# A change to a kernel

A Trainium2 kernel in raw Bass. Each change is traced through the code before it is run; then its result is given, and at the end why.

## The inputs

From the reference program:

~~~python
kernel_name = 'mk_adaln_attn_ffn_d1_seqx_r4_b869f1'
~~~

The reference program's inputs, by name, type and shape:

~~~text
x: float32 [32, 64, 256]
cond_256: float32 [32, 64]
L0_cond_rms_w: float32 [256]
L0_cond_wg_W: float32 [256, 8]
L0_cond_wg_b: float32 [8]
L0_cond_gg_W: float32 [64, 8]
L0_cond_gg_b: float32 [8]
L0_cond_W1: float32 [8, 256, 512]
L0_cond_b1: float32 [8, 512]
L0_cond_W2: float32 [8, 512, 512]
L0_cond_b2: float32 [8, 512]
L0_cond_W3: float32 [8, 512, 256]
L0_cond_b3: float32 [8, 256]
L0_attn_Wq: float32 [256, 1024]
L0_attn_bq: float32 [1024]
L0_attn_Wk: float32 [256, 1024]
L0_attn_bk: float32 [1024]
L0_attn_Wv: float32 [256, 1024]
L0_attn_bv: float32 [1024]
L0_attn_Wo: float32 [1024, 256]
L0_attn_bo: float32 [256]
L0_cond2_Wqkv: float32 [768, 256]
L0_cond2_bqkv: float32 [768]
L0_cond2_Wout: float32 [256, 256]
L0_cond2_bout: float32 [256]
L0_cond2_Wc1: float32 [256, 320]
L0_cond2_bc1: float32 [256]
L0_cond2_Wc2: float32 [16, 256]
L0_cond2_bc2: float32 [16]
L0_cond2_We1: float32 [256, 64]
L0_cond2_be1: float32 [256]
L0_cond2_We2: float32 [256, 256]
L0_cond2_be2: float32 [256]
L0_cond2_ln_g: float32 [256]
L0_cond2_ln_b: float32 [256]
L0_ffn_weight: float32 [256, 256]
L0_ffn_bias: float32 [256]
L0_ffn_delta_w: float32 [256, 8]
L0_ffn_delta_act: float32 [1]
~~~

## The kernel

This version passes the check below. Parts that the changes do not touch are left out, as marked.

~~~python
from contextlib import ExitStack
import numpy as np
import concourse.bass as bass
from concourse import mybir
F32 = mybir.dt.float32
BF16 = mybir.dt.bfloat16
F16 = mybir.dt.float16
I32 = mybir.dt.int32
ALU = mybir.AluOpType
ACT = mybir.ActivationFunctionType
X = mybir.AxisListType.X
P = 128
BATCH, SEQ, HID, COND = 32, 64, 256, 64
TOK = BATCH * SEQ
TT = TOK // P
KH = HID // P
EXP, MID, TOPK = 8, 512, 2
KM = MID // P
UNIT = 64
UNITS = P // UNIT
FULL = 33
# ... lines 22 to 24 left out
MIXED = -(-max(units_left(small) for small in range(EXP + 1)) // UNITS)
HOST = -(-(TOPK * TOK - EXP * UNIT) // P)
SLOT_TILES = FULL + MIXED
# ... lines 28 to 35 left out
PAIR = 2 * D2
HALF = H1 // 2
GATE_PAD = 32
BLK = 32
NBLK = HID // BLK
# ... lines 41 to 44 left out
XG = 4
# ... lines 46 to 51 left out
HALF_ROWS = dict(bv=HALF * D1, bv2=HALF * D2)
SETUP_ROWS = dict(be2=HID, ln_g=HID, ln_b=HID)
AUG = dict(cond=BATCH, gg=EXP, wc1=HID, we1=HID)
AUG_K = COND + 2
def offsets(fields):
    out, at = {}, 0
# ... lines 58 to 63 left out
def exists(t, n):
    return not isinstance(t, int) or 0 <= t < n
# ... lines 66 to 71 left out
def mixed(p):
    return FIRST_MIXED <= p <= LAST_MIXED
# ... lines 74 to 84 left out
    def __init__(self, engine, sem, base=0):
        self.engine, self.sem, self.base, self.n = engine, sem, base, 0
# ... lines 87 to 95 left out
def build(nc, t_in, out):
    ctx = ExitStack()
    with ctx:
        sb = lambda name, shape, dt=F32: ctx.enter_context(nc.sbuf_tensor(name, shape, dt))
        sem = lambda name: ctx.enter_context(nc.semaphore(name))
# ... lines 101 to 103 left out
        arena = sb("arena", [P, EXP * 4096])
# ... lines 105 to 112 left out
        half_off, half_n = offsets(HALF_ROWS)
        half_rows = sb("half_rows", [P, half_n])
        aug_off, aug_n = offsets(AUG)
        b3 = sb("b3", [P, EXP * HID])
        wffn = sb("wffn", [P, KH, PARTS, HID], BF16)
        ident = sb("ident", [P, P])
        before = sb("before", [P, P], BF16)
# ... lines 120 to 132 left out
        h1_t = [sb(f"h1_t{n}", [P, KM, P]) for n in range(2)]
        h2_t = [sb(f"h2_t{n}", [P, KM, P]) for n in range(2)]
        w1_now = sb("w1_now", [P, KH, MID])
        w2_now = sb("w2_now", [P, KM, MID])
# ... lines 137 to 139 left out
        half_row = lambda name: half_rows[:, half_off[name][0]:half_off[name][1]]
        W1_AT, W2_AT, W3_AT, E_SIZE = 0, KH * MID, KH * MID + KM * MID, 4096
        class Region:
            def __init__(self, buffer, at, end):
                self.buffer, self.at, self.end = buffer, at, end
            def __call__(self, *shape, parts=P):
                n = int(np.prod(shape))
                assert self.at + n <= self.end
                ap = self.buffer[0:parts, self.at:self.at + n]
                self.at += n
                if len(shape) == 2:
                    ap = ap.rearrange("p (a b) -> p a b", b=shape[1])
                if len(shape) == 3:
                    ap = ap.rearrange("p (a b c) -> p a b c", b=shape[1], c=shape[2])
                return ap
        SETUP_FROM = 3
        r = Region(arena, SETUP_FROM * E_SIZE, EXP * E_SIZE)
        aug = r(aug_n, parts=AUG_K)
        part = lambda name, k: aug[0:k, aug_off[name][0]:aug_off[name][1]]
        x_t = r(KH, TOK)
# ... lines 160 to 167 stand in the diff
        best = [r(TT), r(TT)]
        first = r(TT)
        iota_m8 = r(TT, EXP)
# ... lines 171 to 180 left out
        half = lambda n: r(n).bitcast(F16)
        lo_f, hi_f, ids_h = half(N2), half(N2), half(N2)
        iota_lo, iota_hi, iota_id = r(P, 2), r(SLOT_TILES, 2), r(TOPK, TT)
        iota_lo_h, iota_hi_h = half(P), half(SLOT_TILES)
        pairs = lambda ap, n: ap.rearrange("p (m n two) -> p m n two", n=n, two=2)
        lo_hot = pairs(half(N2 * P), P)
        hi_hot = pairs(half(N2 * SLOT_TILES), SLOT_TILES)
        hi_ids = pairs(half(N2 * SLOT_TILES), SLOT_TILES)
        r = Region(l1_weights, 0, 4 * L1_SIZE)
        set_off, set_n = offsets(SETUP_ROWS)
        setup_rows = r(set_n)
        we2 = r(KH, HID)
        f_hid = r(KH, BATCH)
        f_a, f_b = (r(HID, parts=BATCH) for _ in range(2))
        f_s = r(8, parts=BATCH)
        f_t = r(KH, BATCH)
        fa, fa_max = r(SEQ, parts=BATCH), r(4, parts=BATCH)
        w_raw, w_delta = r(KH, HID), r(KH, NBLK)
# ... lines 199 to 248 left out
        ps = ctx.enter_context(nc.psum_tensor("ps", [P, 8, 512], F32))
        bank = lambda b, n=512, parts=P: ps[0:parts, b, 0:n]
# ... lines 251 to 255 left out
        heads = lambda bank_: bank_.rearrange("p (h k) -> p h k", k=SEQ)
        xt_loaded = [sem(f"xt_loaded{k}") for k in range(KH)]
        small_loaded = sem("small_loaded")
# ... lines 259 to 264 stand in the diff
        dve_step = sem("dve_step")
        gate_ps = sem("gate_ps")
        var_set = sem("var_set")
# ... lines 268 to 272 left out
        experts_set = sem("experts_set")
# ... lines 274 to 292 left out
        arena_free = sem("arena_free")
        field_loaded = sem("field_loaded")
        x_gathered = [sem(f"x_gathered{n}") for n in range(XG)]
# ... lines 296 to 356 left out
        aug_loaded = sem("aug_loaded")
        b3_loaded = sem("b3_loaded")
        gatew_set = sem("gatew_set")
# ... lines 360 to 366 stand in the diff
        ids_ps = sem("ids_ps")
        ids_set = sem("ids_set")
# ... lines 369 to 376 left out
        h2r_set = sem("h2r_set")
        h1r_turned = sem("h1r_turned")
# ... lines 379 to 412 stand in the diff
            for dst, name in ((wq, "wq"), (wk, "wk"), (wv, "wv"), (wo, "wo")):
                sp.dma_start(dst[:, :, :], t_in[name].rearrange("(k p) n -> p k n", p=P)).then_inc(w1_loaded, 16)
            sp.wait_ge(w1_set, SLOT_TILES)
            for dst, name in ((wq2, "wq2"), (wk2, "wk2"), (wv2, "wv2"), (wc1, "wc1"), (wout2, "wout2")):
                sp.dma_start(dst, t_in[name].rearrange("(k p) n -> p k n", p=P)).then_inc(l2w_loaded, 16)
            sp.dma_start(x_in, t_in["x"][0:P, :]).then_inc(x_tile, 16)
            sp.wait_ge(w2_set, SLOT_TILES)
            sp.dma_start(field_t.rearrange("p t q -> p (t q)"),
                         fa_out.rearrange("(o b) q -> o (b q)", o=1).to_broadcast([P, BATCH * SEQ])).then_inc(field_loaded, 16)
            for t in range(TT + 2):
                if exists(t - 2, TT):
                    sp.wait_ge(fin_set, t - 1)
                    sp.dma_start(out[(t - 2) * P:(t - 1) * P, :], fin).then_inc(stored, 16)
                if exists(t + 1, TT):
                    sp.wait_ge(x1_set, t + 1)
                    sp.dma_start(x_in, t_in["x"][(t + 1) * P:(t + 2) * P, :]).then_inc(x_tile, 16)
            sp.wait_ge(stored, 16 * TT)
        @block.gpsimd
        def _(pool):
            pool.memset(ident[:, :], 0.0).then_inc(ident_set, 1)
# ... lines 433 to 435 left out
            for table, pattern, cm in ((iota_m8, [[0, TT], [1, EXP]], 0), (tile_start, [[P, FULL]], 0),
                                       (iota_lo, [[1, P], [0, 2]], 0), (iota_hi, [[1, SLOT_TILES], [0, 2]], 0),
# ... lines 438 to 441 left out
            pool.affine_select(out=ident[:, :], in_=ident[:, :], compare_op=ALU.not_equal, fill=1.0, base=0,
# ... lines 443 to 446 left out
            for half in range(2):
                if half:
                    pool.wait_ge(mask_set, 1)
# ... lines 450 to 460 stand in the diff
            for j in range(SLOT_TILES):
                if j >= XG:
                    pool.wait_ge(xt_ps, j - XG + 1)
                pool.indirect_dma_start(
                    out=xg[j % XG][:, :], out_offset=None, in_=t_in["x"],
                    in_offset=bass.IndirectOffsetOnAxis(ap=slot_tok[:, slot_tile(j):slot_tile(j) + 1], axis=0)).then_inc(x_gathered[j % XG], 16)
                if mixed(j - 2):
# ... lines 468 to 474 left out
                    pool.indirect_dma_start(
                        out=b1_rows[n % BIAS_BUFS], out_offset=None, in_=t_in["b1"],
                        in_offset=bass.IndirectOffsetOnAxis(ap=row_expert[:, n:n + 1], axis=0)).then_inc(b1_gathered[n % BIAS_BUFS], 16)
                if mixed(j - 4):
# ... lines 479 to 481 left out
                    pool.indirect_dma_start(
                        out=b2_rows[n % BIAS_BUFS], out_offset=None, in_=t_in["b2"],
                        in_offset=bass.IndirectOffsetOnAxis(ap=row_expert[:, n:n + 1], axis=0)).then_inc(b2_gathered[n % BIAS_BUFS], 16)
            pool.wait_ge(w1_set, SLOT_TILES)
            for t in range(TT):
                if t == 0:
                    pool.wait_ge(y_stored, 16 * (LAST_MIXED + 1))
                else:
                    pool.wait_ge(m_set, t)
                    pool.wait_ge(y_stored, 16 * SLOT_TILES)
                for c in range(TOPK):
                    pool.indirect_dma_start(
                        out=yg[:, c, :], out_offset=None, in_=expert_out if t else expert_out[0:(LAST_MIXED + 1) * P, :],
                        in_offset=bass.IndirectOffsetOnAxis(ap=slot_of[:, c, t:t + 1], axis=0)).then_inc(y_gathered, 16)
                if t == 0:
                    pool.wait_ge(w2_set, SLOT_TILES)
                    pool.memset(v2, 0.0).then_inc(v2_zeroed, 1)
        @block.tensor
        def _(pe):
            mm = pe.matmul
            def keep_busy(n):
# ... lines 503 to 515 stand in the diff
                for g in range(4):
                    mm(ps[g * GATE_PAD:(g + 1) * GATE_PAD, 0, :], gate_w[:, k, :], x_t[:, k, g * 512:(g + 1) * 512],
                       start=k == 0, stop=False, tile_position=(0, g * GATE_PAD))
                pe.wait_ge(squared, k + 1)
                pe.wait_ge(squared_rest, k + 1)
                for g in range(4):
# ... lines 522 to 533 stand in the diff
            for k in range(KH):
                last = mm(ps[:, 4, (KH + k) * BATCH:(KH + k + 1) * BATCH], part("wc1", AUG_K)[:, k * P:(k + 1) * P],
                          part("cond", AUG_K), start=True, stop=True)
            last.then_inc(fhid_ps, 1)
            pe.wait_ge(masks_set, 1)
            mm(bank(2, TT * EXP), before[:, :], maskb[:, :], start=True, stop=True)
            mm(bank(3, TT * EXP), ones[:, :], maskb[:, :], start=True, stop=True).then_inc(rank_ps, 1)
            for m in range(N2):
                if m % (N2 // 2) == 0:
                    pe.wait_ge(hot_set, m // (N2 // 2) + 1)
                for two in range(2):
                    last = mm(bank(0, SLOT_TILES), lo_hot[:, m, :, two], hi_ids[:, m, :, two],
                              start=m + two == 0, stop=m + two == N2)
            last.then_inc(ids_ps, 1)
            pe.wait_ge(small_loaded, 16 * SMALL)
            pe.wait_ge(fhid_set, 1)
            pe.wait_ge(hidcond_set, 1)
            for k in range(KH):
                last = mm(ps[0:BATCH, 7, 0:HID], f_hid[:, k, :], we2[:, k, :], start=k == 0, stop=k == KH - 1)
            last.then_inc(fp_ps, 1)
            keep_busy(64)
            pe.wait_ge(experts_set, 1)
            flat = arena[:, :]
            def turn_x(j):
                pe.wait_ge(x_gathered[j % XG], 16 * (j // XG + 1))
# ... lines 559 to 591 left out
            def layer2(j):
# ... lines 593 to 607 left out
                for m in range(KM):
                    for k in range(KM):
                        last = mm(ps[:, 2, m * P:(m + 1) * P], w2_now[:, k, m * P:(m + 1) * P], h1_t[j % 2][:, k, :],
                                  start=k == 0, stop=k == KM - 1)
                last.then_inc(l2_ps, 1)
            def turn_h2(j):
# ... lines 614 to 616 left out
                for m in range(KM):
                    last = pe.transpose(ps[:, 3, m * P:(m + 1) * P], h2_rows[:, m * P:(m + 1) * P], ident[:, :])
                last.then_inc(h2r_turned, 1)
            def layer3(j):
                if mixed(j):
# ... lines 622 to 624 left out
                    for k in range(KM):
                        for g in range(UNITS):
                            part_ = slice(g * UNIT, (g + 1) * UNIT)
                            last = mm(ps[part_, 4, 0:HID], h2_t[j % 2][:, k, part_], w3_now[g][:, k, :],
                                      start=k == 0, stop=k == KM - 1, tile_position=(0, g * UNIT))
                    last.then_inc(y_ps, 1)
                    return
                n, tile = nth(j), slot_tile(j)
                if j == EXP:
# ... lines 634 to 640 stand in the diff
                for k in range(KM):
                    last = mm(bank(4, HID), h2_t[j % 2][:, k, :], flat[:, bass.ds(at + k * HID, HID)], start=k == 0, stop=k == KM - 1)
                last.then_inc(y_ps, 1)
            def expert_step(j):
                if exists(j + 1, SLOT_TILES):
                    layer1(j + 1)
                if exists(j + 2, SLOT_TILES):
                    turn_x(j + 2)
                if mixed(j - 1):
                    turn_h2(j - 1)
                if exists(j, SLOT_TILES):
                    layer2(j)
                if mixed(j + 1):
                    turn_h1(j + 1)
                if exists(j - 1, SLOT_TILES):
                    layer3(j - 1)
            def side_stage(j):
                if j == 1:
                    pe.wait_ge(fp_set, 1)
                    for k in range(KH):
                        last = pe.transpose(ps[:, 6, k * BATCH:(k + 1) * BATCH], f_a[:, k * P:(k + 1) * P],
                                            ident[0:BATCH, 0:BATCH])
                    last.then_inc(ft_ps, 1)
                if j == 2:
                    pe.wait_ge(ft_set, 1)
                    pe_tab = col("pe").rearrange("p (k n) -> p k n", k=KH)
                    for k in range(KH):
                        last = mm(ps[0:BATCH, 7, 0:SEQ], f_t[:, k, :], pe_tab[:, k, :], start=k == 0, stop=k == KH - 1)
# ... lines 669 to 683 left out
            def l1_turn_m(t):
# ... lines 685 to 689 left out
                elif t == 0:
                    pe.wait_ge(h1t_set, SLOT_TILES)
# ... lines 692 to 713 left out
            def l1_v(t, s):
# ... lines 715 to 720 left out
                for k in range(KH):
                    for r in range(2):
                        last = mm(ps[r * SEQ:(r + 1) * SEQ, value_bank(t, s), :], m_t[:, k, s * SEQ:(s + 1) * SEQ],
                                  wv[:, k, r * 512:(r + 1) * 512], start=k == 0, stop=k == KH - 1,
                                  tile_position=(0, r * SEQ))
# ... lines 726 to 757 left out
            def l1_context(t):
# ... lines 759 to 762 left out
                for cm in range(4):
                    for s, q in halves():
                        for r in range(2):
                            rows_ = slice(r * SEQ, (r + 1) * SEQ)
                            for g in range(2):
                                at, h = cm * P + s * SEQ, 2 * cm + g
# ... lines 769 to 815 left out
            def l2_v(t):
# ... lines 817 to 819 left out
                for s, q in halves():
                    for k in range(KH):
                        for r in range(2):
                            last = mm(ps[r * SEQ:(r + 1) * SEQ, 6, s * P:(s + 1) * P], x1_t[:, k, q],
                                      wv2[:, k, r * P:(r + 1) * P], start=k == 0, stop=k == KH - 1,
                                      tile_position=(0, r * SEQ))
                last.then_inc(v2_ps, 1)
            def l2_scores(t):
# ... lines 828 to 830 left out
                for odd in range(2):
                    for r in range(2):
                        for g in range(4):
                            rows_ = slice(g * PAIR, (g + 1) * PAIR)
                            at = (2 * odd + r) * SEQ
# ... lines 836 to 847 left out
            def l2_context(t):
# ... lines 849 to 851 left out
                for s, q in halves():
                    for odd in range(2):
                        for r in range(2):
                            rows_ = slice(r * SEQ, (r + 1) * SEQ)
                            for g in range(4):
                                last = mm(ps[g * PAIR:(g + 1) * PAIR, 4 + r, s * SEQ:(s + 1) * SEQ], v2[rows_, s, 2 * g + odd, :],
                                          pt2[rows_, l2_slot(g, odd, r) // 2, q], start=odd == 0, stop=odd == 1,
                                          tile_position=(r * SEQ, g * PAIR))
# ... lines 860 to 947 left out
        def _(act):
            f = act.activation
            act.dma_start(aug, t_in["aug"]).then_inc(aug_loaded, 16)
            for k in range(KH):
                act.wait_ge(xt_loaded[k], 16)
                f(sq_t[:, k, 0:TOK // 2], x_t[:, k, 0:TOK // 2], ACT.Square).then_inc(squared, 1)
            act.wait_ge(gate_ps, 1)
            act.copy(gate_t, bank(0)).then_inc(gatet_set, 1)
# ... lines 956 to 958 left out
            f(expo, expo, ACT.Exp).then_inc(expo_set, 1)
            act.wait_ge(fhid_ps, 1)
# ... lines 961 to 967 stand in the diff
            act.wait_ge(tanh_set, 2)
            f(w_scale, w_scale, ACT.Exp, scale=0.5 * LN2).then_inc(pow_set, 1)
# ... lines 970 to 972 left out
            act.wait_ge(experts_set, 1)
            def copy_x(j):
                act.wait_ge(xt_ps, j + 1)
                if j:
                    act.wait_ge(l1_ps, j)
                act.copy(xg_t[:, :, :], ps[:, 5, 0:KH * P].rearrange("p (k q) -> p k q", k=KH)).then_inc(xt_set, 1)
            def relu1(j):
                if mixed(j):
                    act.wait_ge(h1r_turned, nth(j) + 1)
                    act.wait_ge(l2_ps, j - 1)
                    f(h1_t[j % 2][:, :, :], ps[:, 1, :].rearrange("p (k q) -> p k q", k=KM), ACT.Relu).then_inc(h1t_set, 1)
                    return
                tile = slot_tile(j)
                if j == EXP:
                    act.wait_ge(experts_set, 2)
# ... lines 988 to 991 left out
                at = col_off["b1"][0]
                for k in range(KM):
                    last = f(h1_t[j % 2][:, k, :], ps[:, 0, k * P:(k + 1) * P], ACT.Relu, bias=cols[:, bass.ds(e * KM + at + k, 1)])
                last.then_inc(h1t_set, 1)
            def relu2_mixed(j):
                act.wait_ge(h2r_turned, nth(j) + 1)
                act.wait_ge(y_ps, j - 1)
                f(h2_t[j % 2][:, :, :], ps[:, 3, :].rearrange("p (k q) -> p k q", k=KM), ACT.Relu).then_inc(h2m_set, 1)
            def take_w3(j):
# ... lines 1001 to 1007 stand in the diff
                    at = act.snap(e * E_SIZE + W3_AT)
                    last = act.copy(w3_now[g].rearrange("p k n -> p (k n)"), arena[:, bass.ds(at, KM * HID)])
# ... lines 1010 to 1013 left out
            def expert_step(j):
                if mixed(j - 1):
                    take_w3(j - 1)
                    if exists(j + 2, SLOT_TILES):
                        copy_x(j + 2)
                    relu2_mixed(j - 1)
                    store_y(j - 2)
# ... lines 1021 to 1029 stand in the diff
                if exists(j - 1, SLOT_TILES) and not mixed(j):
                    store_y(j - 1)
            def side_stage(j):
# ... lines 1033 to 1095 left out
            def l2_k(t):
# ... lines 1097 to 1099 left out
                for odd in range(2):
                    for c in range(C2):
                        at = odd * C2 + c
# ... lines 1103 to 1139 left out
            act.wait_ge(w2_set, SLOT_TILES)
# ... lines 1141 to 1182 left out
        def _(dve):
# ... lines 1184 to 1210 left out
            dve.wait_ge(consts_set, 8)
            step(dve.tensor_copy(iota_lo_h, iota_lo.rearrange("p n two -> p (n two)")))
            step(dve.tensor_copy(iota_hi_h, iota_hi.rearrange("p n two -> p (n two)")))
# ... lines 1214 to 1221 stand in the diff
            dve.wait_ge(gatetok_ps, 1)
            by_tile = lambda b: ps[:, b, :].rearrange("p (n g e) -> p g n e", n=4, g=4)
            quad = lambda ap: ap.rearrange("p (g n) -> p g n", n=4)
            step(ts(quad(var), by_tile(2)[:, :, :, EXP], 1.0 / HID, RMS_EPS, ALU.mult, ALU.add))
# ... lines 1226 to 1229 left out
            step(tt(newton, newton, rstd, ALU.mult))
            step(tt(newton, newton, rstd, ALU.mult))
            step(ts(newton, newton, -0.5, 1.5, ALU.mult, ALU.add))
# ... lines 1233 to 1239 stand in the diff
                step(tt(eq, src, bc(best[c], EXP), ALU.is_equal))
                step(tt(eq, eq, iota_m8, ALU.mult))
                step(red(first, eq, X, ALU.min))
                step(tt(mask[c], iota_m8, bc(first, EXP), ALU.is_equal))
                if c == 0:
                    step(stt(masked, mask[0], NEG, logit, ALU.mult, ALU.add))
            tt(maskb[:, :].rearrange("p (i e) -> p i e", e=EXP), mask[0], mask[1], ALU.add).then_inc(masks_set, 1)
            step(tt(best[1], best[1], best[0], ALU.subtract))
            tt(expo, logit, bc(best[0], EXP), ALU.subtract).then_inc(expo_set, 1)
# ... lines 1249 to 1251 left out
            per_e = lambda ap: ap.unsqueeze(1).to_broadcast([P, TT, EXP])
# ... lines 1253 to 1298 left out
            step(tt(hi_hot, by_pair(hi_f, SLOT_TILES), table(iota_hi_h, SLOT_TILES), ALU.is_equal))
            step(tt(hi_ids, hi_hot, by_pair(ids_h, SLOT_TILES), ALU.mult))
# ... lines 1301 to 1303 left out
            step(tt(starts_le[0:1, 0:EXP], starts[0:1, 0:3 * EXP].unsqueeze(1).to_broadcast([1, EXP, 3 * EXP]),
                    bc(tile_start[0:1, 0:EXP], 3 * EXP), ALU.is_le))
            dve.wait_ge(ids_ps, 1)
            dve.tensor_copy(slot_tok[:, :], bank(0, SLOT_TILES)).then_inc(ids_set, 1)
            step(red(segment_f[0:1, 0:EXP], starts_le[0:1, 0:EXP], X, ALU.add))
            step(ts(segment[0:1, 0:EXP], segment_f[0:1, 0:EXP], -1.0, None, ALU.add))
            ts(tile_expert[:, 0:EXP], segment[0:1, 0:EXP], EXP - 1, None, ALU.bitwise_and).then_inc(experts_set, 1)
# ... lines 1311 to 1315 left out
            tt(weight_of[:, 1, :], gate_inv, weight_of[:, 0, :], ALU.mult).then_inc(arena_free, 1)
            dve.wait_ge(arena_free, 1)
            def expert(j):
                tile = slot_tile(j)
                return dve.value_load(tile_expert[0:1, tile:tile + 1], min_val=0, max_val=EXP - 1)
            experts_of = {}
# ... lines 1322 to 1347 stand in the diff
                    for g in range(UNITS):
                        at = dve.snap(experts_of[j][g] * E_SIZE + W2_AT)
# ... lines 1350 to 1358 stand in the diff
                dve.wait_ge(l1_ps, j + 1)
                dve.wait_ge(b1_gathered[n % BIAS_BUFS], 16 * (n // BIAS_BUFS + 1))
                if n:
                    dve.wait_ge(h1r_turned, n)
                tt(h1_rows, bank(0), b1_rows[n % BIAS_BUFS], ALU.add).then_inc(h1r_set, 1)
            def add_b2(j):
# ... lines 1365 to 1369 left out
                tt(h2_rows, bank(2), b2_rows[n % BIAS_BUFS], ALU.add).then_inc(h2r_set, 1)
            def relu2(j):
                e = expert(j)
# ... lines 1373 to 1375 left out
                at = col_off["b2"][0]
                for k in range(KM):
                    last = ts(h2_t[j % 2][:, k, :], ps[:, 2, k * P:(k + 1) * P], cols[:, bass.ds(e * KM + at + k, 1)], 0.0,
                              ALU.add, ALU.max)
                last.then_inc(h2t_set, 1)
            def add_b3(j):
                if mixed(j):
                    dve.wait_ge(y_ps, j + 1)
                    dve.wait_ge(y_stored, 16 * j)
                    for g in range(UNITS):
                        part_ = slice(g * UNIT, (g + 1) * UNIT)
                        last = tt(y[part_, :], ps[part_, 4, 0:HID], b3[part_, bass.ds(experts_of[j][g] * HID, HID)], ALU.add)
                    last.then_inc(y_set, 1)
                    return
                e = expert(j)
# ... lines 1391 to 1396 stand in the diff
                    return
                dve.wait_ge(y_gathered, 16 * TOPK * (t + 1))
# ... lines 1399 to 1402 left out
            def expert_step(j):
                if mixed(j + 1):
                    add_b1(j + 1)
                if exists(j + 2, SLOT_TILES):
# ... lines 1407 to 1409 left out
                if mixed(j):
                    add_b2(j)
                if exists(j + 1, SLOT_TILES):
                    take_w2(j + 1)
                if exists(j, SLOT_TILES) and not mixed(j):
                    relu2(j)
                if exists(j - 1, SLOT_TILES):
                    add_b3(j - 1)
            def side_stage(j):
                if j == -1:
                    dve.wait_ge(small_loaded, 16 * SMALL)
                    dve.wait_ge(fp_ps, 1)
                    step(tt(f_a, ps[0:BATCH, 7, 0:HID], srow("be2"), ALU.add))
# ... lines 1423 to 1439 left out
                if j == 1:
                    dve.wait_ge(ft_ps, 1)
                    dve.tensor_copy(f_t, ps[:, 6, 0:KH * BATCH].rearrange("p (k b) -> p k b", k=KH)).then_inc(ft_set, 1)
                if j == 2:
                    dve.wait_ge(falog_ps, 1)
                    step(red(fa_max[:, 0:1], ps[0:BATCH, 7, 0:SEQ], X, ALU.max))
                    ts(fa, ps[0:BATCH, 7, 0:SEQ], fa_max[:, 0:1], None, ALU.subtract).then_inc(falog_set, 1)
                if j == 1:
                    dve.wait_ge(row_slot_set, 1)
                    rest = slice(EXP, FULL)
                    step.go(tt(starts_le[0:1, rest], starts[0:1, 0:3 * EXP].unsqueeze(1).to_broadcast([1, FULL - EXP, 3 * EXP]),
                               bc(tile_start[0:1, rest], 3 * EXP), ALU.is_le))
                    step(tt(row_starts_le, starts[:, 0:3 * EXP].unsqueeze(1).to_broadcast([P, MIXED, 3 * EXP]),
# ... lines 1453 to 1457 left out
                    ts(tile_expert[:, rest], segment[0:1, rest], EXP - 1, None, ALU.bitwise_and).then_inc(experts_set, 1)
# ... lines 1459 to 1464 left out
                if j == 3:
                    dve.wait_ge(faexp_set, 1)
                    step(red(fa_max[:, 1:2], fa, X, ALU.add))
                    step(dve.reciprocal(fa_max[:, 2:3], fa_max[:, 1:2]))
# ... lines 1469 to 1475 stand in the diff
                if j == 5:
                    step(stt(xb(two(w_tmp)), xb(two(w_raw)), 1.0, bc(two(w_inv), BLK), ALU.mult, ALU.mult))
                    step(ts(w_tmp, w_tmp, FP4_MAX, -FP4_MAX, ALU.min, ALU.max))
# ... lines 1479 to 1486 left out
                if j == 8:
# ... lines 1488 to 1490 left out
                    step(dve.tensor_copy(ident_h[:, :], ident[:, :]))
                    step(dve.tensor_copy(wffn[:, :, 0, :], wq_turned))
                    step(tt(w_tmp, wq_turned, wffn[:, :, 0, :], ALU.subtract))
                if j == 9:
                    step(dve.tensor_copy(wffn[:, :, 1, :], w_tmp))
# ... lines 1496 to 1506 stand in the diff
                dve.wait_ge(v_ps, 2 * t + s + 1)
                tt(v[:, s, :], bank(value_bank(t, s)), half_row("bv"), ALU.add).then_inc(vb_set, 1)
            def l1_mask(t, n):
# ... lines 1510 to 1513 left out
                step(tt(e1[:, h, :], e1[:, h, :], causal[:, :].unsqueeze(1).to_broadcast([P, 8, SEQ]), ALU.mult))
# ... lines 1515 to 1530 left out
            def l1_bias_o(t):
# ... lines 1532 to 1534 left out
                tt(o_rows, bank(1, HID), row("bo"), ALU.add).then_inc(ob_set, 1)
# ... lines 1536 to 1553 left out
            def l2_v(t):
# ... lines 1555 to 1559 left out
                for s in range(2):
                    dst = v2[:, s, :, :].rearrange("p (g o) (w d) -> p g (o w) d", o=2, w=2)[:, :, 0::3, :]
                    src = lambda ap: ap.rearrange("p (g o d) -> p g o d", o=2, d=D2)
# ... lines 1563 to 1571 left out
            def l2_shift(t, n):
# ... lines 1573 to 1575 left out
                tt(u2[:, h, :].rearrange("p (b h) k -> p b h k", b=2), S2[n],
                   by_bank(mx2[:, h]).unsqueeze(3).to_broadcast([P, 2, 4, SEQ]), ALU.subtract).then_inc(u2_set, 1)
# ... lines 1578 to 1604 left out
            def l2_bias_a(t):
# ... lines 1606 to 1608 left out
                tt(a_rows, bank(6, HID), row("bout"), ALU.add).then_inc(a_set, 1)
# ... lines 1610 to 1618 left out
            def l2_result(t):
# ... lines 1620 to 1625 left out
                stt(fin, bank(7, HID), act_inv[:, 0:1], x1_bias, ALU.mult, ALU.add).then_inc(fin_set, 1)
# ... lines 1627 to 1655 left out
def kernel(x, cond_256, L0_cond_rms_w, L0_cond_wg_W, L0_cond_wg_b, L0_cond_gg_W, L0_cond_gg_b, L0_cond_W1, L0_cond_b1,
# ... lines 1657 to 1670 left out
    inv = np.float32(10000.0) ** np.repeat(np.arange(0, HID, 2, dtype=np.float32) / np.float32(HID), 2)
    pe = np.sin(pos[:, None] / inv[None, :]).astype(np.float32)
    wqkv = a(L0_cond2_Wqkv).reshape(3, HID, HID)
    bqkv = a(L0_cond2_bqkv).reshape(3, HID)
    def split_pairs(m):
        heads = a(m).reshape(-1, H2 // 2, 2, D2)
        parts = [np.zeros_like(heads), np.zeros_like(heads)]
        for odd in range(2):
            parts[odd][:, :, odd] = heads[:, :, odd]
        return np.concatenate([v.reshape(-1, HID) for v in parts], axis=1)
    cols = dict(
        rms=chunks(L0_cond_rms_w, KH), wg=krows(L0_cond_wg_W, KH),
        b1=a(L0_cond_b1).reshape(EXP, KM, P).transpose(2, 0, 1).reshape(P, -1),
        b2=a(L0_cond_b2).reshape(EXP, KM, P).transpose(2, 0, 1).reshape(P, -1),
# ... lines 1685 to 1687 left out
        parity=np.stack([(np.arange(P) // D2 % 2 == odd).astype(np.float32) for odd in range(2)], axis=1))
    rows = dict(bo=a(L0_attn_bo), bout=a(L0_cond2_bout),
                bffn=a(L0_ffn_bias), bc2=a(L0_cond2_bc2)[order], delta=a(L0_ffn_delta_act))
    half_rows = dict(bv=a(L0_attn_bv).reshape(2, -1), bv2=bqkv[2].reshape(2, -1))
    setup_rows = dict(be2=a(L0_cond2_be2), ln_g=a(L0_cond2_ln_g), ln_b=a(L0_cond2_ln_b))
    one = np.ones((1, BATCH), np.float32)
    wc1 = a(L0_cond2_Wc1)
    aug = dict(
        cond=np.concatenate([a(cond_256).T, one, one]),
        gg=np.concatenate([a(L0_cond_gg_W), a(L0_cond_wg_b)[None], a(L0_cond_gg_b)[None]]),
# ... lines 1698 to 1709 stand in the diff
        "wc1": c(wc1[:, :HID].T), "wout2": c(a(L0_cond2_Wout).T),
    }
    nc = bacc.Bacc("TRN2", target_bir_lowering=False, num_devices=1)
    t_in = {name: nc.dram_tensor(f"in_{name}", v.shape, mybir.dt.from_np(v.dtype), kind="ExternalInput").ap()
            for name, v in arrays.items()}
    out = nc.dram_tensor("out", (TOK, HID), F32, kind="ExternalOutput").ap()
    build(nc, t_in, out)
    result = run_bass_kernel_spmd(nc, [{f"in_{name}": v for name, v in arrays.items()}], core_ids=[0])
    return result.results[0]["out"].reshape(BATCH, SEQ, HID)
~~~

## The check

Each version is built for the chip and then run in the instruction-level simulator with its race detector on. The run must end, and the outputs must be finite and agree with the reference within bounds. A version can fail by a data race, a semaphore race, a deadlock, NaN or inf, wrong values, a read of memory that it has not written, or a refusal by the build. The simulator fills memory that was never written with NaN and refuses most reads of bytes that still belong to an earlier tile.

## Change 1, to the kernel above

~~~diff
--- before.py
+++ after.py
@@ -160,8 +160,7 @@
         sq_t = r(KH, TOK)
         gate_w = r(KH, GATE_PAD)
         ones_w = r(GATE_PAD)
-        gg_w = r(GATE_PAD, parts=AUG_K)
-        gate_t, cond_t = r(4 * P), r(4 * P)
+        gate_t = r(4 * P)
         var, rstd, newton = (r(TT) for _ in range(3))
         logit, masked, expo = r(TT, EXP), r(TT, EXP), r(TT, EXP)
         eq, mask = r(TT, EXP), [r(TT, EXP), r(TT, EXP)]
@@ -259,6 +258,7 @@
         moe_loaded = sem("moe_loaded")
         w1_loaded = sem("w1_loaded")
         ffn_loaded = sem("ffn_loaded")
+        half_loaded = sem("half_loaded")
         consts_set = sem("consts_set")
         ident_set = sem("ident_set")
         mask_set = sem("mask_set")
@@ -360,7 +360,6 @@
         squared = sem("squared")
         squared_rest = sem("squared_rest")
         cond_ps = sem("cond_ps")
-        gg_set = sem("gg_set")
         gatet_set = sem("gatet_set")
         gatetok_ps = sem("gatetok_ps")
         hot_set = sem("hot_set")
@@ -379,34 +378,33 @@
         h2r_turned = sem("h2r_turned")
         h2m_set = sem("h2m_set")
         block = ctx.enter_context(nc.Block())
-        SMALL = 5
+        SMALL = 4
         @block.sync
         def _(sp):
             sp.dma_start(cols[:, :], t_in["cols"]).then_inc(cols_loaded, 16)
             for k in range(KH):
                 sp.dma_start(x_t[:, k, :], t_in["x_t"][k * P:(k + 1) * P, :]).then_inc(xt_loaded[k], 16)
+            for k in range(KH):
+                sp.wait_ge(xt_loaded[k], 16)
             sp.dma_start(rows[:, :], t_in["rows"].to_broadcast([P, row_n])).then_inc(small_loaded, 16)
+            sp.dma_start(we2, t_in["we2_t"].rearrange("(k p) n -> p k n", p=P)).then_inc(small_loaded, 16)
+            sp.dma_start(w_delta, t_in["ffn_dw"].rearrange("(k p) n -> p k n", p=P)).then_inc(small_loaded, 16)
+            sp.dma_start(setup_rows, t_in["setup_rows"].to_broadcast([P, set_n])).then_inc(small_loaded, 16)
+            for e in range(EXP):
+                if e == SETUP_FROM:
+                    sp.wait_ge(moe_loaded, 16 * e)
+                    sp.dma_start(b3[:, :], t_in["b3"].to_broadcast([P, EXP * HID])).then_inc(b3_loaded, 16)
+                    sp.wait_ge(arena_free, 1)
+                    for n in range(2):
+                        sp.wait_ge(x_gathered[n], 16)
+                elif e:
+                    sp.wait_ge(moe_loaded, 16 * e)
+                sp.dma_start(arena[:, e * E_SIZE:(e + 1) * E_SIZE], t_in["experts"][e]).then_inc(moe_loaded, 16)
+                if e == SETUP_FROM + 1:
+                    sp.dma_start(w_raw, t_in["ffn_w"].rearrange("(k p) n -> p k n", p=P)).then_inc(ffn_loaded, 16)
             for half in range(2):
                 sp.dma_start(half_rows[half * SEQ:(half + 1) * SEQ, :],
-                             t_in["half_rows"][half:half + 1, :].to_broadcast([SEQ, half_n])).then_inc(small_loaded, 16)
-            sp.dma_start(setup_rows, t_in["setup_rows"].to_broadcast([P, set_n])).then_inc(small_loaded, 16)
-            sp.dma_start(we2, t_in["we2_t"].rearrange("(k p) n -> p k n", p=P)).then_inc(small_loaded, 16)
-            sp.dma_start(w_raw, t_in["ffn_w"].rearrange("(k p) n -> p k n", p=P)).then_inc(ffn_loaded, 16)
-            sp.dma_start(w_delta, t_in["ffn_dw"].rearrange("(k p) n -> p k n", p=P)).then_inc(ffn_loaded, 16)
-            def expert(e):
-                at = e * E_SIZE
-                for name, off, k, n in (("w1", W1_AT, KH, MID), ("w2", W2_AT, KM, MID), ("w3", W3_AT, KM, HID)):
-                    sp.dma_start(arena[:, at + off:at + off + k * n].rearrange("p (k n) -> p k n", n=n),
-                                 t_in[name][e].rearrange("(k p) n -> p k n", p=P)).then_inc(moe_loaded, 16)
-            for e in range(EXP):
-                if e == 0:
-                    expert(e)
-                    sp.dma_start(b3[:, :], t_in["b3"].to_broadcast([P, EXP * HID])).then_inc(b3_loaded, 16)
-                    continue
-                sp.wait_ge(moe_loaded, 48 * e)
-                if e == SETUP_FROM:
-                    sp.wait_ge(arena_free, 1)
-                expert(e)
+                             t_in["half_rows"][half:half + 1, :].to_broadcast([SEQ, half_n])).then_inc(half_loaded, 16)
             sp.wait_ge(setup_done, 1)
             sp.wait_ge(fa_stored, 16)
             sp.wait_ge(y_ps, LAST_MIXED + 1)
@@ -450,11 +448,6 @@
                 part_ = causal[half * SEQ:(half + 1) * SEQ, :]
                 pool.affine_select(out=part_, in_=part_, compare_op=ALU.is_ge, fill=0.0, base=0,
                                    pattern=[[-1, SEQ]], channel_multiplier=1).then_inc(mask_set, 1)
-            pool.wait_ge(mask_set, 2)
-            pool.memset(gg_w, 0.0).then_inc(gg_set, 1)
-            pool.wait_ge(gg_set, 1)
-            pool.wait_ge(aug_loaded, 16)
-            pool.tensor_copy(gg_w[:, 0:EXP], part("gg", AUG_K)).then_inc(gg_set, 1)
             pool.iota(row_slot, pattern=[[P, MIXED]], base=FULL * P, channel_multiplier=1,
                       allow_small_or_imprecise_dtypes=True).then_inc(row_slot_set, 1)
             pool.wait_ge(ids_set, 1)
@@ -503,13 +496,7 @@
                 for _ in range(n):
                     mm(bank(6, P), ones[:, :], ones[:, :], start=True, stop=True)
             pe.wait_ge(consts_set, 1)
-            keep_busy(24)
-            pe.wait_ge(gg_set, 2)
-            for g in range(4):
-                last = mm(ps[g * GATE_PAD:(g + 1) * GATE_PAD, 1, :], gg_w,
-                          part("cond", AUG_K)[:, g * 8:(g + 1) * 8].unsqueeze(2).to_broadcast([AUG_K, 8, SEQ]),
-                          start=True, stop=True, tile_position=(0, g * GATE_PAD))
-            last.then_inc(cond_ps, 1)
+            keep_busy(32)
             pe.wait_ge(gatew_set, 2)
             for k in range(KH):
                 pe.wait_ge(xt_loaded[k], 16)
@@ -522,12 +509,17 @@
                     last = mm(ps[g * GATE_PAD:(g + 1) * GATE_PAD, 0, :], ones_w, sq_t[:, k, g * 512:(g + 1) * 512],
                               start=False, stop=k == KH - 1, tile_position=(0, g * GATE_PAD))
             last.then_inc(gate_ps, 1)
-            pe.wait_ge(gatet_set, 2)
+            pe.wait_ge(gatet_set, 1)
             pe.wait_ge(consts_set, 8)
-            for b, src in ((2, gate_t), (3, cond_t)):
-                for n in range(4):
-                    last = pe.transpose(ps[:, b, n * P:(n + 1) * P], src[:, n * P:(n + 1) * P], ident[:, :])
+            for n in range(4):
+                last = pe.transpose(ps[:, 2, n * P:(n + 1) * P], gate_t[:, n * P:(n + 1) * P], ident[:, :])
             last.then_inc(gatetok_ps, 1)
+            pe.wait_ge(aug_loaded, 16)
+            for i in range(TT):
+                last = mm(ps[:, 3, i * EXP:(i + 1) * EXP],
+                          part("cond", AUG_K)[:, 2 * i:2 * i + 2].unsqueeze(2).to_broadcast([AUG_K, 2, SEQ]),
+                          part("gg", AUG_K), start=True, stop=True)
+            last.then_inc(cond_ps, 1)
             for k in range(KH):
                 last = mm(ps[:, 4, k * BATCH:(k + 1) * BATCH], part("we1", COND + 1)[:, k * P:(k + 1) * P],
                           part("cond", COND + 1), start=True, stop=True)
@@ -634,7 +626,7 @@
                     pe.wait_ge(experts_set, 2)
                 e = pe.value_load(tile_expert[0:1, tile:tile + 1], min_val=0, max_val=EXP - 1)
                 at = pe.snap(e * E_SIZE + W3_AT)
-                pe.wait_ge(moe_loaded, 48 * (e + 1))
+                pe.wait_ge(moe_loaded, 16 * (e + 1))
                 pe.wait_ge(h2t_set, n + 1)
                 if j:
                     pe.wait_ge(y_set, j)
@@ -961,7 +953,6 @@
             f(f_hid, ps[:, 4, 0:KH * BATCH].rearrange("p (k b) -> p k b", k=KH), ACT.Relu).then_inc(fhid_set, 1)
             act.copy(hid_cond[:, :, :], ps[:, 4, KH * BATCH:2 * KH * BATCH].rearrange("p (k b) -> p k b", k=KH)
                      ).then_inc(hidcond_set, 1)
-            act.wait_ge(ffn_loaded, 32)
             act.wait_ge(small_loaded, 16 * SMALL)
             f(w_scale, w_delta, ACT.Tanh, scale=4.0).then_inc(tanh_set, 1)
             f(act_inv[:, 0:1], row("delta"), ACT.Tanh, scale=4.0).then_inc(tanh_set, 1)
@@ -1001,7 +992,7 @@
                 if nth(j) == 0:
                     act.wait_ge(setup_done, 1)
                     act.wait_ge(fa_stored, 16)
-                    act.wait_ge(moe_loaded, 48 * EXP)
+                    act.wait_ge(moe_loaded, 16 * EXP)
                 act.wait_ge(y_ps, j)
                 for g in range(UNITS):
                     e = act.value_load(row_expert[g * UNIT:g * UNIT + 1, nth(j):nth(j) + 1], min_val=0, max_val=EXP - 1)
@@ -1021,9 +1012,11 @@
                     if exists(j + 1, SLOT_TILES):
                         relu1(j + 1)
                 else:
+                    if j == -1:
+                        copy_x(1)
                     if exists(j + 1, SLOT_TILES) and not mixed(j + 1):
                         relu1(j + 1)
-                    if exists(j + 2, SLOT_TILES):
+                    if exists(j + 2, SLOT_TILES) and j != -1:
                         copy_x(j + 2)
                     if mixed(j + 1):
                         relu1(j + 1)
@@ -1214,8 +1207,6 @@
             step(dve.tensor_copy(ids_h, iota_id.rearrange("p c i -> p (c i)")))
             step(dve.memset(scan_zero, 0.0))
             step(dve.memset(seg[:, 0:1], 0.0))
-            dve.wait_ge(cond_ps, 1)
-            dve.tensor_copy(cond_t, bank(1)).then_inc(gatet_set, 1)
             for k in range(KH):
                 dve.wait_ge(xt_loaded[k], 16)
                 tt(sq_t[:, k, TOK // 2:TOK], x_t[:, k, TOK // 2:TOK], x_t[:, k, TOK // 2:TOK], ALU.mult).then_inc(squared_rest, 1)
@@ -1233,7 +1224,8 @@
             step(tt(rstd, rstd, newton, ALU.mult))
             quad_e = logit.rearrange("p (g n) e -> p g n e", n=4)
             step(tt(quad_e, by_tile(2)[:, :, :, 0:EXP], quad(rstd).unsqueeze(3).to_broadcast([P, 4, 4, EXP]), ALU.mult))
-            step(tt(quad_e, quad_e, by_tile(3)[:, :, :, 0:EXP], ALU.add))
+            dve.wait_ge(cond_ps, 1)
+            step(tt(logit, logit, bank(3, TT * EXP).rearrange("p (i e) -> p i e", e=EXP), ALU.add))
             for c in range(TOPK):
                 src = logit if c == 0 else masked
                 step(red(best[c], src, X, ALU.max))
@@ -1322,26 +1314,30 @@
             def unit_expert(j, g):
                 return dve.value_load(row_expert[g * UNIT:g * UNIT + 1, nth(j):nth(j) + 1], min_val=0, max_val=EXP - 1)
             def take_w1(j):
+                if j == EXP:
+                    dve.wait_ge(experts_set, 2)
+                if not mixed(j):
+                    e = expert(j)
+                    at = dve.snap(e * E_SIZE + W1_AT)
                 if j:
                     dve.wait_ge(l1_ps, j)
                 if mixed(j):
                     if nth(j) == 0:
                         dve.wait_ge(setup_done, 1)
                         dve.wait_ge(fa_stored, 16)
-                        dve.wait_ge(moe_loaded, 48 * EXP)
+                        dve.wait_ge(moe_loaded, 16 * EXP)
                     experts_of[j] = [unit_expert(j, g) for g in range(UNITS)]
                     for g in range(UNITS):
                         at = dve.snap(experts_of[j][g] * E_SIZE + W1_AT)
                         last = dve.tensor_copy(w1_of[g][:, :, :].rearrange("p k n -> p (k n)"), arena[:, bass.ds(at, KH * MID)])
                     last.then_inc(w1_set, 1)
                     return
-                if j == EXP:
-                    dve.wait_ge(experts_set, 2)
-                e = expert(j)
-                at = dve.snap(e * E_SIZE + W1_AT)
-                dve.wait_ge(moe_loaded, 48 * (e + 1))
+                dve.wait_ge(moe_loaded, 16 * (e + 1))
                 dve.tensor_copy(w1_now[:, :, :].rearrange("p k n -> p (k n)"), arena[:, bass.ds(at, KH * MID)]).then_inc(w1_set, 1)
             def take_w2(j):
+                if not mixed(j):
+                    e = expert(j)
+                    at = dve.snap(e * E_SIZE + W2_AT)
                 if j:
                     dve.wait_ge(l2_ps, j)
                 if mixed(j):
@@ -1350,9 +1346,7 @@
                         last = dve.tensor_copy(w2_of[g][:, :, :].rearrange("p k n -> p (k n)"), arena[:, bass.ds(at, KM * MID)])
                     last.then_inc(w2_set, 1)
                     return
-                e = expert(j)
-                at = dve.snap(e * E_SIZE + W2_AT)
-                dve.wait_ge(moe_loaded, 48 * (e + 1))
+                dve.wait_ge(moe_loaded, 16 * (e + 1))
                 dve.tensor_copy(w2_now[:, :, :].rearrange("p k n -> p (k n)"), arena[:, bass.ds(at, KM * MID)]).then_inc(w2_set, 1)
             def add_b1(j):
                 n = nth(j)
@@ -1391,6 +1385,8 @@
                 dve.wait_ge(y_ps, j + 1)
                 if j:
                     dve.wait_ge(y_stored, 16 * j)
+                else:
+                    dve.wait_ge(b3_loaded, 16)
                 tt(y[:, :], bank(4, HID), b3[:, bass.ds(e * HID, HID)], ALU.add).then_inc(y_set, 1)
             def l1_mix(t):
                 if not exists(t, TT):
@@ -1469,7 +1465,7 @@
                     ts(fa, fa, fa_max[:, 2:3], FI, ALU.mult, ALU.mult).then_inc(fa_set, 1)
                 two = lambda ap: ap.rearrange("p k n -> p (k n)")
                 if j == 4:
-                    dve.wait_ge(ffn_loaded, 32)
+                    dve.wait_ge(ffn_loaded, 16)
                     dve.wait_ge(pow_set, 2)
                     step(dve.tensor_copy(w_delta, w_scale))
                     block_scales(step, two(w_raw), two(w_amax), two(w_scale), two(w_inv), two(w_delta))
@@ -1496,11 +1492,11 @@
                     step(tt(w_tmp, w_tmp, wffn[:, :, 1, :], ALU.subtract))
                 if j == 10:
                     dve.tensor_copy(wffn[:, :, 2, :], w_tmp).then_inc(setup_done, 1)
-            dve.wait_ge(b3_loaded, 16)
             dve.wait_ge(mask_set, 2)
             for j in range(-2, SLOT_TILES + 1):
                 expert_step(j)
                 side_stage(j)
+            dve.wait_ge(half_loaded, 32)
             def l1_v(t, s):
                 if not exists(t, TT):
                     return
@@ -1698,12 +1694,13 @@
         wc1=np.pad(np.concatenate([wc1[:, HID:].T, a(L0_cond2_bc1)[None]]), ((0, 1), (0, 0))),
         we1=np.pad(np.concatenate([a(L0_cond2_We1).T, a(L0_cond2_be1)[None]]), ((0, 1), (0, 0))))
     join = lambda d, fields, axis: c(np.concatenate([d[name] for name in fields], axis=axis))
+    by_row = lambda m: a(m).reshape(EXP, -1, P, a(m).shape[2]).transpose(0, 2, 1, 3).reshape(EXP, P, -1)
     arrays = {
         "x": c(x2), "x_t": c(x2.T),
         "cols": join(cols, COLS, 1), "aug": join(aug, AUG, 1),
         "rows": join(rows, ROWS, 0)[None], "half_rows": join(half_rows, HALF_ROWS, 1), "setup_rows": join(setup_rows, SETUP_ROWS, 0)[None],
         "we2_t": c(a(L0_cond2_We2).T), "ffn_w": c(a(L0_ffn_weight)), "ffn_dw": c(a(L0_ffn_delta_w).reshape(HID, NBLK)),
-        "w1": c(a(L0_cond_W1)), "w2": c(a(L0_cond_W2)), "w3": c(a(L0_cond_W3)), "b3": c(a(L0_cond_b3).reshape(1, -1)),
+        "experts": c(np.concatenate([by_row(L0_cond_W1), by_row(L0_cond_W2), by_row(L0_cond_W3)], axis=2)), "b3": c(a(L0_cond_b3).reshape(1, -1)),
         "b1": c(a(L0_cond_b1).reshape(EXP, MID)), "b2": c(a(L0_cond_b2).reshape(EXP, MID)),
         "wq": c(a(L0_attn_Wq)), "wk": c(a(L0_attn_Wk)), "wv": c(a(L0_attn_Wv)), "wo": c(a(L0_attn_Wo)),
         "wq2": c(wqkv[0].T), "wk2": c(wqkv[1].T), "wv2": c(wqkv[2].T),
~~~

### Trace

1. Hunks in order.
 - Arena setup region: `gg_w` and `cond_t` go, `gate_t` stays.
 - Semaphores: `half_loaded` is added, `gg_set` is removed.
 - SP: `SMALL` becomes 4. Loads are reordered, one `experts` DMA per expert replaces three, and `b3`, `w_raw` and `half_rows` load later.
 - Pool: the `gg_w` build and its `mask_set` wait go.
 - PE: the condition matmul goes to bank 3 in token layout, with `gatet_set` at 1. Layer 3 waits `16 * (e + 1)`.
 - ACT: the `ffn_loaded` wait goes, `take_w3` waits `16 * EXP`, and `copy_x(1)` comes before `relu1(0)`.
 - DVE: the `cond_t` copy goes, and the logit add reads bank 3. `take_w1` and `take_w2` load registers earlier, the `b3_loaded` wait moves, `ffn_loaded` becomes 16, and a `half_loaded` wait is added.
 - Host: `experts` is packed.

2. Does the new gate product compute the old values? For tile i the stationary operand is `part("cond", AUG_K)[:, 2 * i:2 * i + 2]` broadcast to [66, 2, 64], so output partition p takes batch 2i + p // 64. A tile is 128 tokens and SEQ is 64, so that is the right batch: i=0 gives 0 and 1, i=7 gives 14 and 15, i=15 gives 30 and 31. The moving operand `part("gg", AUG_K)` is [66, 8], and its rows 64 and 65 are the two biases against two rows of ones. Output columns are i*8 to i*8+7, 128 in all.

3. Does that tile order match `logit`? `by_tile(2)` splits columns as n*128 + g*32 + e, and `gate_t` row g*32+e, column n*128+q, is token g*512+n*128+q, so tile 4g+n. `quad_e` puts it at index 4g+n. The add uses `bank(3, TT * EXP)` as (i e) against `logit` as (TT, EXP), so both sides have the same index.

4. Do 16 `start=True` matmuls in one bank damage each other? The Trainium skill (PSUM) says that the flag clears has_written bits over the bank and quadrants, not data. Each product is a single matmul on its own eight columns and nothing accumulates afterwards, so all 16 results remain.

5. Are the operands legal? K=66 partitions start at 0, M=128, N=8, fp32, and the output is fp32 PSUM within one bank. A zero step in a later dim of the stationary operand is an element step along the partition, as the SBUF page allows; dim 0 is untouched. The old code used such a broadcast only as the moving operand, so how the builder takes a three-dim stationary pattern remains a small unknown. The DVE add has one PSUM input.

6. Who orders bank 3? PE increments `cond_ps` on the sixteenth matmul, and matmuls complete in order by the TensorE page. DVE waits `cond_ps` 1 before reading. The next writer is the rank matmul, behind `masks_set`, which DVE raises after the stepped add. Meanwhile DVE reads bank 2, a different bank, and ACT reads bank 4 only after `fhid_ps`. Bank 1's old reader has gone with its writer.

7. Does removing `gg_set` strip another protection? It carried `aug_loaded`; PE now has `pe.wait_ge(aug_loaded, 16)` before the first aug read, and the later `we1` and `wc1` reads follow it. The transposes' ident read keeps `consts_set` 8. DVE keeps its own `mask_set` 2 wait for `causal`. `gatet_set` now has ACT's copy as its one printed increment and its waiter asks for 1.

8. SP counts. `small_loaded` gets rows, we2, w_delta and setup_rows: 4 × 16 = 64 = 16*SMALL. ACT's Tanh of `w_delta` stands after that wait, so the dropped `ffn_loaded` wait is replaced. `ffn_loaded` gets `w_raw` alone, 16, matching side stage 4.

9. Expert counts: e=0 issues with no wait, e=1 waits 16, e=3 waits 48, e=7 waits 112. One expert load is in flight at a time, so value 16(e+1) means experts 0 to e have landed in full. The DMA page warns that two DMAs sharing a semaphore can fill each other's count; here each is awaited before the next. `small_loaded` and `half_loaded` are awaited only at their totals.

10. Can the SP waits close a cycle? At e=3 SP waits `arena_free` and `x_gathered[0..1]`. Arena_free comes from DVE before its expert loop; printed waits on the way, among them `cond_ps` and `ids_ps`, need aug, x and cols data, all issued earlier. The gathers for j=0 and j=1 follow `ids_set` and need no expert. `x_gathered[0]` grows again only at j=4, after `xt_ps` 1, which PE raises behind 16, so 16 is met by the first gather. `w_raw` is issued after expert 4, with no DVE progress beyond arena_free required. No cycle appears.

11. Is the arena overwritten early? Experts 0 to 2 lie below `SETUP_FROM * E_SIZE`. For e=3, `arena_free` follows DVE's `ids_ps` wait, and the aug reads come earlier in PE order than those matmuls. The shorter region only moves offsets.

12. `b3`: its DMA is issued before `arena_free` is awaited. `add_b3(0)` waits `b3_loaded` 16 in its non-mixed branch. Mixed tiles need `setup_done` from side stage 10, so tile 0 is not mixed and every later add follows. `half_rows` readers in printed DVE code, `l1_v` and `l2_v`, follow `half_loaded` 32; both halves are issued before SP's `setup_done` wait.

13. ACT at j=-1: `copy_x(1)` needs `xt_ps` 2 and `l1_ps` 1. PE at j=-1 does layer1(0), then turn_x(1). Layer1(0) needs `xt_set` 1, supplied at ACT's j=-2, and `w1_set` from DVE. Does either need relu1(0)? The first layer has no prior h1; layer1(1), where bank 0 is reused, comes later, at j=0. Parts of `turn_x` are left out. From the printed lines relu1(0) then runs unhindered, and at j=0 the order is relu1(1), copy_x(2), as before.

14. DVE register loads: take_w1(8) and its `experts_set` 2 wait come about step 6, after side stage 1 raised it. Tiles 0 to 7 are ordered by the `arena_free` wait, later than `experts_set` 1 on DVE. Moving a register read ahead of `l1_ps` writes nothing.

15. Host packing: `by_row` gives [e, p, k*n]: 1024 + 2048 + 1024 = 4096 columns, matching W1_AT 0, W2_AT 1024, W3_AT 3072 and the (k n) views. The DMA shapes are both [128, 4096].

16. Nothing traced fails. The riskiest new access is the DVE read of bank 3, closed by `dve.wait_ge(cond_ps, 1)`; the remaining doubts are the broadcast stationary operand and left-out lines of `turn_x`. The forecast is a pass.

Verdict before the run: it passes the check (chance of passing: 83 in 100).

### Result

The version was refused by the build.

~~~text
AssertionError: matmul: the stationary operand (lhsT) lowers to [[32768, 66], [1, 2], [0, 64]], which must be a [K, M] pattern with exactly one free dimension (got 3 dims including the partition dim); slice or rearrange lhsT so its free dims merge (the compiler back end: "RHS AP can only have one free dimension")
  line 1713, in kernel: build(nc, t_in, out)
  line 492, in build: @block.tensor
  line 519, in _: last = mm(ps[:, 3, i * EXP:(i + 1) * EXP],
~~~

## Trying a fix

The message prints the lowered stationary operand of the matmul into bank 3: 66 partitions, then a batch dim [1, 2] and a token dim [0, 64]. That is three dims with the partition dim, and only one free dim is allowed. The change made `part("cond", AUG_K)[:, 2 * i:2 * i + 2].unsqueeze(2).to_broadcast([AUG_K, 2, SEQ])` stationary; a step of 1 followed by a step of 0 cannot merge. Steps 5 and 16 left this open and did not settle it. The repair can supply one batch column at a time. Column 2 * i + r, repeated over SEQ, is [0, 64] alone, and its product belongs on partitions r * SEQ to (r + 1) * SEQ. Two column tiles do this, as in `l1_v`, without a copy of the condition in SBUF. No other printed stationary operand is broadcast over two dims.

~~~diff
--- before.py
+++ after.py
@@ -517,7 +517,8 @@
             pe.wait_ge(aug_loaded, 16)
             for i in range(TT):
-                last = mm(ps[:, 3, i * EXP:(i + 1) * EXP],
-                          part("cond", AUG_K)[:, 2 * i:2 * i + 2].unsqueeze(2).to_broadcast([AUG_K, 2, SEQ]),
-                          part("gg", AUG_K), start=True, stop=True)
+                for r in range(2):
+                    last = mm(ps[r * SEQ:(r + 1) * SEQ, 3, i * EXP:(i + 1) * EXP],
+                              part("cond", AUG_K)[:, 2 * i + r:2 * i + r + 1].to_broadcast([AUG_K, SEQ]),
+                              part("gg", AUG_K), start=True, stop=True, tile_position=(0, r * SEQ))
             last.then_inc(cond_ps, 1)
             for k in range(KH):
~~~

Each stationary operand now has 66 partitions and one free dim of 64, and the 32 products fill the same 128 columns on all partitions. Every product is a closed group on its own elements, so clearing bits loses no data. The last one still raises `cond_ps` to 1. The remaining risks are a builder rule against a zero step in a stationary operand and a fault that the refusal hid in the reordered loads. A pass is more likely. Chance of passing: 77 in 100.

The patched version failed with a data race.

~~~text
RaceCondition: Serialization hazard (Pool instruction with Q7 core 0 writing SBUF partitions 64-79 then Pool instruction with Q7 core 4 writing SBUF partitions 64-79): the earlier instruction is Pool instruction #18 and engine Pool is only synchronized with Pool instructions through #17 when the current instruction issues; two Q7 cores both reading, or both writing, the same 16 SBUF partitions at the same time can corrupt data and hang the Pool engine (seen on trn2 hardware). Make the Pool engine wait for the earlier instruction's completion before it issues the current one.
Earlier instruction:
I-181 :  PL TensorScalarAffineSelect wait:S[mask_set]>=1 out=[dt.float32@causal_set+4096:[[64, 64], [1, 64]]] in=[R[Pool_zero], dt.float32@causal_set+4096:[[64, 64], [1, 64]]] base=0 pattern=[[-1, 64]] channel_multiplier=1 compare_op=AluOpType.is_ge fill_value=nan  update:S[mask_set]++1
[cut]
~~~

### A second try, on top of the first

The run shows that the first fault is gone: the build accepts the 32 gate products, and a fault that the refusal hid now appears. Pool instruction #18 is the mask `affine_select` for `half` 1, on 64 partitions from 64, so its core 0 writes partitions 64-79. It waits for `mask_set` 1, the first half's increment, and raises the count to 2. The message cuts off the later instruction; in the printed Pool order it is the `row_slot` iota, likely over all 128 partitions from 0, whose core 4 writes 64-79. Pool is synchronized only through #17. The change removed `pool.wait_ge(mask_set, 2)` together with the `gg_w` build. Step 7 looked for protection in `gg_set` and in the wait that DVE keeps, but that wait does not order Pool. Pool itself has to wait for 2 before the iota; none of the `gg_w` work need return.

~~~diff
--- before.py
+++ after.py
@@ -449,4 +449,5 @@
                 pool.affine_select(out=part_, in_=part_, compare_op=ALU.is_ge, fill=0.0, base=0,
                                    pattern=[[-1, SEQ]], channel_multiplier=1).then_inc(mask_set, 1)
+            pool.wait_ge(mask_set, 2)
             pool.iota(row_slot, pattern=[[P, MIXED]], base=FULL * P, channel_multiplier=1,
                       allow_small_or_imprecise_dtypes=True).then_inc(row_slot_set, 1)
~~~

The two mask instructions raise `mask_set` to 2 without needing anything later from Pool, so the wait ends and closes no cycle. It completes #18 before the iota issues, as in the original kernel. No later printed Pool compute instruction starts at partition 64. What remains is the risk that the reordered loads, `copy_x(1)` or the zero-step operand hide another fault in the part of the run not yet reached. Chance of passing: 80 in 100.

The patched version passed the check.

The run confirms both patches: the build takes the `[AUG_K, SEQ]` broadcast as stationary, and the Pool hazard is gone; the patched version was not run on a chip. The patch cures both faults. It gives up the overlap between the second mask instruction and the iota, and forms the condition product in 32 matmuls in place of 16. That the later instruction is the `row_slot` iota rests on the printed order, and its width on left-out lines.

## Why change 1 failed

The deciding rule comes from the build: a stationary operand has one free dim. Here the two free dims could merge only if the outer step, 1, equalled the inner step times the inner count, and that product is 0. Before the change the two-dim broadcast was the moving operand, and the stationary one was the plain `gg_w`.

The second rule concerns Pool. By the Trainium skill (GPSIMD Engine Reference), consecutive Pool instructions are not a barrier between Q7 cores. The cores are counted from the operand's start partition, so where an operand that starts at 64 overlaps one that starts at 0, they give the same 16 partitions to different cores. That hazard is real on trn2. The `mask_set` 2 wait, written before the `gg_w` memset, had also protected the iota behind it.

On a chip. The build refuses this version, so no program exists and nothing reaches a chip.

The trace in hindsight. Step 5 met the first fault and noted that "how the builder takes a three-dim stationary pattern remains a small unknown". It checked partitions, sizes, dtype, bank and the zero step, but not the number of free dims. The SBUF page that it cites tells how later dims step along a partition; that does not settle how many free dims a stationary operand may have.

The printed code gave the cue. The old matmul put this broadcast on the moving side, as step 5 itself says, and the printed stationary operands of the earlier kernel have one free dim each. Writing the view as step and count pairs would have shown two dims that cannot merge.

Step 7 asked whether the removal of `gg_set` stripped another protection, and for `mask_set` it looked only at DVE's readers of `causal`. Step 1 had listed the Pool wait among the removed lines. The question left out was which Pool instruction now follows the one on partitions 64 and up.

Step 16 ranked the DVE read of bank 3 as the riskiest access and forecast a pass. The doubt about the stationary operand was the first fault, and the removed Pool wait the second. The batch and column mappings worked out in steps 2 and 3 hold, and the repaired product keeps them. The argument of step 4 holds for its 32 matmuls too.

To carry over. When a change moves a broadcast or multi-dim view from the moving to the stationary side of a matmul, write the operand as step and count pairs and check that its free dims merge into one. When it removes Pool work, check whether a wait that goes with it also kept apart two Pool instructions whose operands start at different partitions.
